# GpSimd start-up in the attention prologue: an int8-input scaling instruction added before the constants and absmax are set

A Trainium2 kernel in raw Bass, reviewed for correctness before it was run.

## The reference

~~~python
import numpy as np
import jax
import jax.numpy as jnp
def _softmax(x, axis=-1):
    return jax.nn.softmax(x, axis=axis)
def _gelu(x):
    return jax.nn.gelu(x, approximate=True)
def _silu(x):
    return jax.nn.silu(x)
def _sigmoid(x):
    return jax.nn.sigmoid(x)
def _layernorm(x, axis=-1, eps=1e-05):
    m = jnp.mean(x, axis=axis, keepdims=True)
    v = jnp.var(x, axis=axis, keepdims=True)
    return (x - m) / jnp.sqrt(v + eps)
def _scatter_add(tgt, idx, src, axis=0):
    return tgt.at[idx].add(src)
def _segment_sum(src, seg, n):
    return jax.ops.segment_sum(src, seg, n)
kernel_name = 'mk_seq_preln_d1_jaxref_r4_31269d'
def setup_inputs(seed: int=0):
    np.random.seed(seed)
    _w = jnp.asarray
    def _L0_attn_setup():
        import jax, jax.numpy as jnp
        import numpy as np
        HIDDEN = 1024
        NUM_HEADS = 32
        HEAD_DIM = HIDDEN // NUM_HEADS
        def _fp8_roundtrip(x):
            return x.astype(jnp.float8_e4m3fn).astype(jnp.float32)
        key = jax.random.key(seed)
        ks = jax.random.split(key, 10)
        B, S = (2, 1024)
        hidden_states = jax.random.normal(ks[0], (B, S, HIDDEN), dtype=jnp.float32)
        scale = 0.02
        def lin(kw, kb):
            w = jax.random.normal(kw, (HIDDEN, HIDDEN), dtype=jnp.float32) * scale
            b = jax.random.normal(kb, (HIDDEN,), dtype=jnp.float32) * scale
            return (w, b)
        wq, bq = lin(ks[1], ks[2])
        wk, bk = lin(ks[3], ks[4])
        wv, bv = lin(ks[5], ks[6])
        wl, bl = lin(ks[7], ks[8])
        wq, bq = (_fp8_roundtrip(wq), _fp8_roundtrip(bq))
        wk, bk = (_fp8_roundtrip(wk), _fp8_roundtrip(bk))
        wv, bv = (_fp8_roundtrip(wv), _fp8_roundtrip(bv))
        return {'hidden_states': hidden_states, 'wq': wq, 'bq': bq, 'wk': wk, 'bk': bk, 'wv': wv, 'bv': bv, 'wl': wl, 'bl': bl}
    _L0_attn_in = _L0_attn_setup()
    def _L0_ffn_setup():
        import jax, jax.numpy as jnp
        import numpy as np
        NF4_CODE = jnp.array([-1.0, -0.6961928009986877, -0.5250730514526367, -0.39491748809814453, -0.28444138169288635, -0.18477343022823334, -0.09105003625154495, 0.0, 0.07958029955625534, 0.16093020141124725, 0.24611230194568634, 0.33791524171829224, 0.44070982933044434, 0.5626170039176941, 0.7229568362236023, 1.0], dtype=jnp.float32)
        BLOCKSIZE = 64
        def nf4_quant_dequant(w):
            shape = w.shape
            flat = w.reshape(-1, BLOCKSIZE)
            absmax = jnp.max(jnp.abs(flat), axis=1, keepdims=True)
            normalized = flat / jnp.where(absmax == 0, 1.0, absmax)
            bounds = (NF4_CODE[:-1] + NF4_CODE[1:]) * 0.5
            idx = jnp.searchsorted(bounds, normalized)
            return (NF4_CODE[idx] * absmax).reshape(shape)
        key = jax.random.key(seed)
        k1, k2, k3, kx = jax.random.split(key, 4)
        D, H = (1024, 2752)
        scale = 0.02
        w1 = jax.random.normal(k1, (H, D), jnp.float32) * scale
        w2 = jax.random.normal(k2, (H, D), jnp.float32) * scale
        w3 = jax.random.normal(k3, (D, H), jnp.float32) * scale
        x = jax.random.normal(kx, (2, 512, D), jnp.float32)
        return {'x': x, 'w1': w1, 'w2': w2, 'w3': w3}
    _L0_ffn_in = _L0_ffn_setup()
    _d = {'L0_attn_hidden_states': _L0_attn_in['hidden_states'], 'L0_attn_wq': _L0_attn_in['wq'], 'L0_attn_bq': _L0_attn_in['bq'], 'L0_attn_wk': _L0_attn_in['wk'], 'L0_attn_bk': _L0_attn_in['bk'], 'L0_attn_wv': _L0_attn_in['wv'], 'L0_attn_bv': _L0_attn_in['bv'], 'L0_attn_wl': _L0_attn_in['wl'], 'L0_attn_bl': _L0_attn_in['bl'], 'L0_ffn_w1': _L0_ffn_in['w1'], 'L0_ffn_w2': _L0_ffn_in['w2'], 'L0_ffn_w3': _L0_ffn_in['w3']}
    _x0 = _d['L0_attn_hidden_states']
    _d['L0_attn_hidden_states'] = jax.random.normal(jax.random.fold_in(jax.random.key(seed), 1), (1, 2048, 1024), dtype=_x0.dtype)
    del _x0
    return _d
def reference(L0_attn_hidden_states, L0_attn_wq, L0_attn_bq, L0_attn_wk, L0_attn_bk, L0_attn_wv, L0_attn_bv, L0_attn_wl, L0_attn_bl, L0_ffn_w1, L0_ffn_w2, L0_ffn_w3):
    def _L0_attn_ref(hidden_states, wq, bq, wk, bk, wv, bv, wl, bl):
        import jax, jax.numpy as jnp
        import numpy as np
        HIDDEN = 1024
        NUM_HEADS = 32
        HEAD_DIM = HIDDEN // NUM_HEADS
        def _fp8_roundtrip(x):
            return x.astype(jnp.float8_e4m3fn).astype(jnp.float32)
        B, S, E = hidden_states.shape
        H, D = (NUM_HEADS, HEAD_DIM)
        q = (hidden_states @ wq.T + bq).reshape(B, S, H, D)
        k = (hidden_states @ wk.T + bk).reshape(B, S, H, D)
        v = (hidden_states @ wv.T + bv).reshape(B, S, H, D)
        latent = hidden_states @ wl.T + bl
        scores = jnp.einsum('bshd,bstd->bsht', q, k) / np.sqrt(D).astype(np.float32)
        probs = jax.nn.softmax(scores, axis=-1)
        context = jnp.einsum('bsht,bstd->bshd', probs, v).reshape(B, S, E)
        return context
    def _L0_ffn_ref(x, w1, w2, w3):
        import jax, jax.numpy as jnp
        import numpy as np
        NF4_CODE = jnp.array([-1.0, -0.6961928009986877, -0.5250730514526367, -0.39491748809814453, -0.28444138169288635, -0.18477343022823334, -0.09105003625154495, 0.0, 0.07958029955625534, 0.16093020141124725, 0.24611230194568634, 0.33791524171829224, 0.44070982933044434, 0.5626170039176941, 0.7229568362236023, 1.0], dtype=jnp.float32)
        BLOCKSIZE = 64
        def nf4_quant_dequant(w):
            shape = w.shape
            flat = w.reshape(-1, BLOCKSIZE)
            absmax = jnp.max(jnp.abs(flat), axis=1, keepdims=True)
            normalized = flat / jnp.where(absmax == 0, 1.0, absmax)
            bounds = (NF4_CODE[:-1] + NF4_CODE[1:]) * 0.5
            idx = jnp.searchsorted(bounds, normalized)
            return (NF4_CODE[idx] * absmax).reshape(shape)
        dq1 = nf4_quant_dequant(w1)
        dq2 = nf4_quant_dequant(w2)
        dq3 = nf4_quant_dequant(w3)
        gate = jnp.einsum('bsd,hd->bsh', x, dq1)
        up = jnp.einsum('bsd,hd->bsh', x, dq2)
        h = jax.nn.silu(gate) * up
        return jnp.einsum('bsh,dh->bsd', h, dq3)
    x = L0_attn_hidden_states
    x = x + _L0_attn_ref(_layernorm(x, axis=-1), L0_attn_wq, L0_attn_bq, L0_attn_wk, L0_attn_bk, L0_attn_wv, L0_attn_bv, L0_attn_wl, L0_attn_bl)
    x = x + _L0_ffn_ref(_layernorm(x, axis=-1), L0_ffn_w1, L0_ffn_w2, L0_ffn_w3)
    return x
_drawn_inputs = setup_inputs
def setup_inputs(seed=0):
    import zlib
    import numpy as np
    out = dict(_drawn_inputs(seed))
    spreads = {}
    factors = {'L0_attn_bq': 32.693, 'L0_attn_bk': 22.291, 'L0_attn_bv': 8.0}
    for name, (base, spread) in spreads.items():
        noise = np.random.default_rng([zlib.crc32(name.encode()), seed]).standard_normal(out[name].shape)
        drawn = base * np.exp(spread * noise) if base else spread * noise
        out[name] = jnp.asarray(drawn.astype(out[name].dtype))
    for name, factor in factors.items():
        out[name] = (out[name] * factor).astype(out[name].dtype)
    return out
~~~

## The kernel before

This version passed the check below.

Parts that the change does not touch are left out, as marked.

~~~python
from contextlib import ExitStack
import numpy as np
import concourse.bass as bass
from concourse import mybir
F32 = mybir.dt.float32
F16 = mybir.dt.float16
I32 = mybir.dt.int32
I8 = mybir.dt.int8
ALU = mybir.AluOpType
ACT = mybir.ActivationFunctionType
AX = mybir.AxisListType
ALL_MAX = bass.bass_isa.ReduceOp.max
P = 128
QUAD = 32
BANK = 512
EPS = 1e-5
X_SCALE = 2.0 ** 10
TINY = 2.0 ** -60
EXPONENT_BITS = 0x7F800000
BLOCK = 64
NF4 = np.array([-1.0, -0.6961928009986877, -0.5250730514526367, -0.39491748809814453,
                -0.28444138169288635, -0.18477343022823334, -0.09105003625154495, 0.0,
# ... lines 23 to 25 left out
LEVELS = len(NF4) - 1
BOUNDS = (NF4[:-1] + NF4[1:]) * np.float32(0.5)
# ... lines 28 to 38 left out
COMPARE = [strict_compare(b) for b in BOUNDS]
GRID = 2.0 ** 25
HALF_STEP = [float(np.round((np.float64(NF4[i + 1]) - np.float64(NF4[i])) / 2 * GRID) / GRID)
             for i in range(LEVELS)]
SIGN_RING = 6
APART = 2
SUMMED = [k for k in range(LEVELS) if k != APART]
STEPS = len(SUMMED)
# ... lines 47 to 49 left out
    def at(self, base):
        self.base, self.off = base, 0
    def mark(self, ins):
        self.off += 1
        return ins.then_inc(self.sem, 1)
    def wait(self, eng):
        eng.wait_ge(self.sem, self.base + self.off)
def layer(nc, x, wq, bq, wk, bk, wv, bv, w1, w2, w3, out):
    TOK, E = x.shape[-2:]
    FF = w1.shape[0]
    HD = QUAD
    HEADS = E // HD
    C = E // P
    T = TOK // P
    SB = TOK // BANK
    ST_BLOCK = BANK // P
    FT = FF // P
    REST = FF - FT * P
    NB = E // BLOCK
    HALVES = E // BANK
    GROUP = 2
    x_dram = x.rearrange("a s e -> (a s) e")
    x1_dram = nc.dram_tensor("x1", [TOK, E], F32).ap()
    x2_hi_dram = nc.dram_tensor("x2_hi_dram", [TOK, E], F16).ap()
    x2_lo_dram = nc.dram_tensor("x2_lo_dram", [TOK, E], F16).ap()
    with ExitStack() as whole:
        def sem(name):
            return whole.enter_context(nc.semaphore(name))
        def keep(name, shape, dt=F32):
            return whole.enter_context(nc.sbuf_tensor(name, shape, dt))
        bank = whole.enter_context(nc.psum_tensor("bank", [P, 8, BANK], F32))
        ident = keep("ident", [P, P])
        compare_bias = keep("compare_bias", [P, LEVELS])
        power = keep("power", [P, 2])
        absmax = keep("absmax", [P, FT + 1, 3, NB])
        top = keep("top", [P, 4])
        top_all = keep("top_all", [P, 4])
        pow2 = keep("pow2", [P, 4])
        inv_pow2 = keep("inv_pow2", [P, 4])
        w_scale = keep("w_scale", [P, 4])
        un_scale = keep("un_scale", [P, 4])
        stats = keep("stats", [P, 2, 6])
        mean_var = keep("mean_var", [P, 2])
        var_eps = keep("var_eps", [P, 1])
        rstd = keep("rstd", [P, 1])
        row_max = keep("row_max", [P, QUAD])
        row_sum = keep("row_sum", [P, QUAD])
        inv_sum = keep("inv_sum", [P, QUAD])
        consts_set = sem("consts_set")
        dve_seq = sem("dve_seq")
        attend_sync, attend_gpsimd, attend_vector, attend_scalar, attend_tensor, ff_raw, x1_out, x2_out = attention(nc, locals())
        feed_sync, feed_gpsimd, feed_vector, feed_scalar, feed_tensor = feed_forward(nc, locals())
        def both(attend_program, feed_program, eng):
            feed = feed_program(eng)
            attend_program(eng, feed)
            for _ in feed:
                pass
        with nc.Block() as block:
            @block.sync
            def _(sp):
                both(attend_sync, feed_sync, sp)
            @block.gpsimd
            def _(pool):
                both(attend_gpsimd, feed_gpsimd, pool)
            @block.vector
            def _(dve):
                both(attend_vector, feed_vector, dve)
            @block.scalar
            def _(act):
                both(attend_scalar, feed_scalar, act)
            @block.tensor
            def _(pe):
                both(attend_tensor, feed_tensor, pe)
def attention(nc, g):
    C, T, E, NB, FT, REST, HEADS, HD, ST_BLOCK = (g[k] for k in "C T E NB FT REST HEADS HD ST_BLOCK".split())
    bank, ident, sem = g["bank"], g["ident"], g["sem"]
    top, top_all, pow2, inv_pow2, w_scale, un_scale = (g[k] for k in "top top_all pow2 inv_pow2 w_scale un_scale".split())
    stats, mean_var, var_eps, rstd = (g[k] for k in "stats mean_var var_eps rstd".split())
    row_max, row_sum, inv_sum, absmax = (g[k] for k in "row_max row_sum inv_sum absmax".split())
    power, compare_bias, consts_set, dve_seq = (g[k] for k in "power compare_bias consts_set dve_seq".split())
    x_dram, x1_dram, x2_hi_dram, x2_lo_dram = (g[k] for k in "x_dram x1_dram x2_hi_dram x2_lo_dram".split())
    w_qkv = [g["wq"], g["wk"], g["wv"]]
    b_qkv = [g["bq"], g["bk"], g["bv"]]
    w1, w2, w3 = g["w1"], g["w2"], g["w3"]
    seq = Count(dve_seq)
    with ExitStack() as mine:
        def sb(name, shape, dt=F32):
            return mine.enter_context(nc.sbuf_tensor(name, shape, dt))
        wT_hi = sb("wT_hi", [P, 3, C, E], F16)
        wT_lo = sb("wT_lo", [P, 3, C, E], F16)
        lo_sums = sb("lo_sums", [P, 3 * C])
        lo_sum = sb("lo_sum", [P, 2])
        LOADS = 8
        with nc.sbuf_tensor("w_raw0", [P, C, E], F32) as w_raw0:
            pass
        bias = sb("bias", [P, 3, E])
        x_nat = sb("x_nat", [P, 2, E])
        xT_hi = sb("xT_hi", [P, 2, C, P], F16)
        xT_lo = sb("xT_lo", [P, 2, C, P], F16)
        qT = sb("qT", [P, QUAD, HEADS])
        TURN = 6
        w_in = [[sem(f"w_in{m}_{k}") for k in range(LOADS)] for m in range(3)]
        w_seen = sem("w_seen")
        lo_looked = sem("lo_looked")
        lo_sum_ready = sem("lo_sum_ready")
        lo_known = sem("lo_known")
        local_max = sem("local_max")
        global_max = sem("global_max")
        scale_set = sem("scale_set")
        w_turned = sem("w_turned")
        w_hi_done = sem("w_hi_done")
        w_lo_done = sem("w_lo_done")
        bias_in = sem("bias_in")
        x_in = [sem("x_in0"), sem("x_in1")]
        res_in = sem("res_in")
        var_ready = sem("var_ready")
        rstd_ready = sem("rstd_ready")
        normed = sem("normed")
        x_turned = sem("x_turned")
        x_hi_done = sem("x_hi_done")
        x_lo_done = sem("x_lo_done")
        held = sem("held")
        def load_x(sp, n, slot):
            sp.dma_start(x_nat[:, slot], x_dram[bass.ds(n * P, P), :]).then_inc(x_in[slot], 16)
        def load_res(sp, n):
            sp.dma_start(x_res[:], x_dram[bass.ds(n * P, P), :]).then_inc(res_in, 16)
        def moments(dve, rows, part, mv, ve, ready):
            for h in range(2):
                last = nc.vector.bn_stats(part[:, h], rows[:, h * BANK:(h + 1) * BANK])
            seq.mark(last)
            seq.wait(dve)
            dve.sem_inc(held, 1)
            seq.mark(nc.vector.bn_aggr(mv[:], part[:].rearrange("p h s -> p (h s)")))
            seq.wait(dve)
            nc.vector.tensor_scalar(ve[:], mv[:, 1:2], EPS, None, ALU.add).then_inc(ready, 1)
        def norm_stats(dve, n, slot, loaded):
            dve.wait_ge(x_in[slot], 16 * loaded)
            moments(dve, x_nat[:, slot], stats, mean_var, var_eps, var_ready)
        def inv_std(pool, n):
            pool.wait_ge(var_ready, n + 1)
            nc.gpsimd.tensor_tensor(rstd[:], var_eps[:], power[:, 0:1], ALU.pow).then_inc(rstd_ready, 1)
        def norm_apply(dve, n, slot):
            dve.wait_ge(rstd_ready, n + 1)
            nc.vector.tensor_scalar(x_nat[:, slot], x_nat[:, slot], mean_var[:, 0:1], rstd[:, 0:1],
                                    ALU.subtract, ALU.mult).then_inc(normed, 1)
        def turn(rows, done):
            for h in range(2):
                for c in range(4 * h, 4 * h + 4):
                    last = nc.tensor.transpose(bank[:, TURN + h, (c % 4) * P:(c % 4 + 1) * P], rows[:, c * P:(c + 1) * P], ident[:])
                last.then_inc(done, 1)
        def split_hi(act, n, hi, turned, hi_done):
            for h in range(2):
                act.wait_ge(turned, 2 * n + h + 1)
                nc.scalar.activation(hi[:, 4 * h:4 * h + 4].rearrange("p c s -> p (c s)"), bank[:, TURN + h],
                                     ACT.Copy, scale=X_SCALE).then_inc(hi_done, 1)
        def split_lo(dve, n, lo, hi, hi_done, lo_done):
            for h in range(2):
                dve.wait_ge(hi_done, 2 * n + h + 1)
                nc.vector.scalar_tensor_tensor(lo[:, 4 * h:4 * h + 4].rearrange("p c s -> p (c s)"), bank[:, TURN + h], X_SCALE,
                                               hi[:, 4 * h:4 * h + 4].rearrange("p c s -> p (c s)"),
                                               ALU.mult, ALU.subtract).then_inc(lo_done, 1)
        RING = 4
        FILLS = C * 2
        PART = C // LOADS
        LOOKS = {4 + k: k for k in range(LOADS)}
        SCALE = 13
        STATS, NORM = 4, 8
        with (nc.sbuf_tensor("w_raw1", [P, C, E], F32) as w_raw1, nc.sbuf_tensor("w_raw2", [P, C, E], F32) as w_raw2,
              nc.sbuf_tensor("part_max", [P, 3, LOADS], F32) as part_max,
              nc.sbuf_tensor("lo_abs", [P, E], F16) as lo_abs, nc.Block() as block):
            w_raw = [w_raw0, w_raw1, w_raw2]
            @block.sync
            def _(sp):
                for m in range(3):
                    rows = w_qkv[m].rearrange("(t p) d -> p t d", p=P)
                    for k in range(LOADS):
                        part = slice(k * PART, (k + 1) * PART)
                        sp.dma_start(w_raw[m][:, part], rows[:, part]).then_inc(w_in[m][k], 16)
                sp.wait_ge(w_turned, FILLS)
                load_x(sp, 0, 0)
                load_x(sp, 1, 1)
                for m in range(3):
                    sp.dma_start(bias[:, m], b_qkv[m].rearrange("(o n) -> o n", o=1).to_broadcast([P, E])).then_inc(bias_in, 16)
            @block.gpsimd
            def _(pool):
                pool.memset(ident[:], 0.0).then_inc(consts_set, 1)
                pool.memset(absmax[:], 0.0).then_inc(consts_set, 1)
                pool.memset(power[:, 0:1], -0.5).then_inc(consts_set, 1)
                pool.memset(power[:, 1:2], 0.5).then_inc(consts_set, 1)
                for i in range(LEVELS):
                    pool.memset(compare_bias[:, i:i + 1], COMPARE[i][1]).then_inc(consts_set, 1)
                pool.wait_ge(consts_set, 1)
                pool.affine_select(out=ident[:], in_=ident[:], compare_op=ALU.not_equal, fill=1.0, base=0,
                                   pattern=[[-1, P]], channel_multiplier=1).then_inc(consts_set, 1)
                for m in range(3):
                    pool.wait_ge(local_max, m + 1)
                    nc.gpsimd.partition_all_reduce(top_all[:, m:m + 1], top[:, m:m + 1], P, ALL_MAX).then_inc(global_max, 1)
                inv_std(pool, 0)
                pool.wait_ge(lo_sum_ready, 1)
                nc.gpsimd.partition_all_reduce(lo_sum[:, 1:2], lo_sum[:, 0:1], P, ALL_MAX).then_inc(lo_known, 1)
            @block.vector
            def _(dve):
                def look(m, k):
                    dve.wait_ge(w_in[m][k], 16)
                    nc.vector.tensor_reduce(part_max[:, m, k:k + 1], w_raw[m][:, k * PART:(k + 1) * PART].rearrange("p t d -> p (t d)"),
                                            AX.X, ALU.max, apply_absolute_value=True).then_inc(w_seen, 1)
                    if k == LOADS - 1:
                        dve.wait_ge(w_seen, LOADS * (m + 1))
                        nc.vector.tensor_reduce(top[:, m:m + 1], part_max[:, m], AX.X, ALU.max).then_inc(local_max, 1)
                def find_scale(m):
                    col = slice(m, m + 1)
                    dve.wait_ge(global_max, m + 1)
                    seq.mark(nc.vector.tensor_scalar(pow2[:, col], top_all[:, col], TINY, None, ALU.max))
                    seq.wait(dve)
                    seq.mark(nc.vector.tensor_scalar(pow2[:, col].bitcast(I32), pow2[:, col].bitcast(I32),
                                                     EXPONENT_BITS, None, ALU.bitwise_and))
                    seq.wait(dve)
                    seq.mark(nc.vector.reciprocal(inv_pow2[:, col], pow2[:, col]))
                    seq.mark(nc.vector.tensor_scalar(un_scale[:, col], pow2[:, col], 2.0 ** -14 / X_SCALE, None, ALU.mult))
                    seq.wait(dve)
                    nc.vector.tensor_scalar(w_scale[:, col], inv_pow2[:, col], 2.0 ** 14, None, ALU.mult).then_inc(scale_set, 1)
                for k in range(LOADS):
                    look(0, k)
                find_scale(0)
                for m in range(3):
                    dve.wait_ge(scale_set, m + 1)
                    for f in range(FILLS):
                        n = m * FILLS + f
                        c, half = f // 2, f % 2
                        dst = (slice(None), m, c, slice(half * BANK, half * BANK + BANK))
                        dve.wait_ge(w_hi_done, n + 1)
                        nc.vector.scalar_tensor_tensor(wT_lo[dst], bank[:, n % RING], w_scale[:, m:m + 1], wT_hi[dst],
                                                       ALU.mult, ALU.subtract).then_inc(w_lo_done, 1)
                        if m < 2 and f in LOOKS:
                            look(m + 1, LOOKS[f])
                        elif m < 2 and f == SCALE:
                            find_scale(m + 1)
                        elif m == 2 and f == STATS:
                            norm_stats(dve, 0, 0, 1)
                        elif m == 2 and f == NORM:
                            norm_apply(dve, 0, 0)
                split_lo(dve, 0, xT_lo[:, 0], xT_hi[:, 0], x_hi_done, x_lo_done)
                dve.wait_ge(lo_looked, 3 * C)
                nc.vector.tensor_reduce(lo_sum[:, 0:1], lo_sums[:], AX.X, ALU.max).then_inc(lo_sum_ready, 1)
            @block.scalar
            def _(act):
                def look_at_lo(q):
                    act.wait_ge(w_lo_done, 2 * q + 2)
                    if q > 0:
                        act.wait_ge(lo_looked, q)
                    nc.scalar.activation(lo_abs[:], wT_lo[:, q // C, q % C], ACT.Abs,
                                         accum_out=lo_sums[:, q:q + 1]).then_inc(lo_looked, 1)
                for m in range(3):
                    act.wait_ge(scale_set, m + 1)
                    for f in range(FILLS):
                        n = m * FILLS + f
                        c, half = f // 2, f % 2
                        act.wait_ge(w_turned, n + 1)
                        nc.scalar.activation(wT_hi[:, m, c, half * BANK:half * BANK + BANK], bank[:, n % RING],
                                             ACT.Copy, scale=w_scale[:, m:m + 1]).then_inc(w_hi_done, 1)
                        if half == 1 and n > 1:
                            look_at_lo(n // 2 - 1)
                split_hi(act, 0, xT_hi[:, 0], x_turned, x_hi_done)
                look_at_lo(3 * C - 1)
            @block.tensor
            def _(pe):
                pe.wait_ge(consts_set, 5 + LEVELS)
                for m in range(3):
                    for k in range(LOADS):
                        pe.wait_ge(w_in[m][k], 16)
                    for f in range(FILLS):
                        n = m * FILLS + f
                        c, half = f // 2, f % 2
                        if n >= RING:
                            pe.wait_ge(w_lo_done, n - RING + 1)
                        for j in range(BANK // P):
                            t = half * (BANK // P) + j
                            last = nc.tensor.transpose(bank[:, n % RING, j * P:(j + 1) * P],
                                                       w_raw[m][:, t, c * P:(c + 1) * P], ident[:])
                        last.then_inc(w_turned, 1)
                pe.wait_ge(normed, 1)
                turn(x_nat[:, 0], x_turned)
        qkv = sb("qkv", [P, 3, E])
        x_res = sb("x_res", [P, E])
        x2_hi = sb("x2_hi", [P, C, P], F16)
        x2_lo = sb("x2_lo", [P, C, P], F16)
        kT = sb("kT", [P, QUAD, HEADS])
        vT = sb("vT", [P, QUAD, HD])
        q_diag = sb("q_diag", [P, QUAD, P])
        p_diag = sb("p_diag", [P, QUAD, P])
        probs = sb("probs", [P, QUAD, HEADS])
        flipped = sb("flipped", [P, E])
        ff_raw = sb("ff_raw", [P, E])
        stats2 = sb("stats2", [P, 2, 6])
        mean_var2 = sb("mean_var2", [P, 2])
        var_eps2 = sb("var_eps2", [P, 1])
        rstd2 = sb("rstd2", [P, 1])
        diag_zero = sem("diag_zero")
        projected = sem("projected")
        evacuated = sem("evacuated")
        q_ready = sem("q_ready")
        q_placed = sem("q_placed")
        k_ready = sem("k_ready")
        v_ready = sem("v_ready")
        scores_done = sem("scores_done")
        centered = sem("centered")
        exp_done = sem("exp_done")
        p_ready = sem("p_ready")
        p_placed = sem("p_placed")
        context_done = sem("context_done")
        ctx_read = sem("ctx_read")
        ctx_ready = sem("ctx_ready")
        res_done = sem("res_done")
        x1_out = sem("x1_out")
        var2_ready = sem("var2_ready")
        rstd2_ready = sem("rstd2_ready")
        normed2 = sem("normed2")
        x2_turned = sem("x2_turned")
        x2_hi_done = sem("x2_hi_done")
        x2_lo_done = sem("x2_lo_done")
        x2_out = sem("x2_out")
        ff_in = sem("ff_in")
        absmax_done = sem("absmax_done")
        PROJ_RING = 4
        mixing = bank[:, 4:6].rearrange("p b n -> p (b n)")
        scores = mixing.rearrange("p (t h) -> p t h", h=HEADS)
        context = mixing.rearrange("p (t d) -> p t d", d=HD)
        quadrants = [slice(a * QUAD, (a + 1) * QUAD) for a in range(P // QUAD)]
        LOOP = (T - 4) // 2
        MARKS = 7
        def all_steps(eng, step, feed):
            first_steps(step)
            middle_steps(eng, step, feed)
            last_steps(step, feed)
        def first_steps(step):
            step(0, 0, None, attend=False, end=False)
            step(1, 1, None, end=False)
        def middle_steps(eng, step, feed):
            with eng.Fori(0, LOOP) as it:
                for u in range(2):
                    step(it * 2 + 2 + u, u, it)
            step(T - 2, 0, None)
            step(T - 1, 1, None, normalize=False, feed=feed)
        def last_steps(step, feed):
            step(T, 0, None, project=False, normalize=False, feed=feed)
            step(T + 1, 1, None, project=False, normalize=False, attend=False, feed=feed)
        IN_LOOP = (5, 4)
        assert FT == 2 + 3 * LOOP + 1 and REST
        def looks(n, u, it):
            if it is not None:
                places = [u * IN_LOOP[0] + k for k in range(IN_LOOP[u])]
                return [(it * 3 + 2 + q // 3, q % 3, it * 9 + 6 + q, P) for q in places]
            tiles = {0: (0,), 1: (1,), T - 2: (FT - 1, FT)}.get(n, ())
            return [(tile, m, tile * 3 + m, P if tile < FT else REST) for tile in tiles for m in range(3)]
        def sync(sp, feed):
            def load_ff(tile, m, j, rows):
                first = tile * P
                sp.wait_ge(absmax_done, j + 1)
                if m == 2:
                    sp.sem_inc(held, 1)
                if m < 2:
                    sp.dma_start(ff_raw[0:rows], (w1, w2)[m][bass.ds(first, rows), :]).then_inc(ff_in, 16)
                else:
                    sp.dma_start(ff_raw[:, 0:C * rows].rearrange("p (t h) -> p t h", t=C),
                                 w3.rearrange("(t p) h -> p t h", p=P)[:, :, bass.ds(first, rows)]).then_inc(ff_in, 16)
            def step(n, u, it, project=True, normalize=True, attend=True, end=True, feed=None):
                todo = looks(n, u, it)
                if normalize and not (it is None and n + 2 >= T):
                    sp.wait_ge(x_turned, 2 * n + 2)
                    load_x(sp, n + 2, u)
                for look in todo[:1]:
# ... lines 421 to 454 left out
            sp.wait_ge(x2_out, 32 * (T + 1))
        def gpsimd(pool, feed):
            def step(n, u, it, project=True, normalize=True, attend=True, end=True, feed=None):
                if normalize:
                    inv_std(pool, n + 1)
                if end:
                    pool.wait_ge(ctx_ready, n - 1)
                    pool.wait_ge(res_in, 16 * (n - 1))
                    nc.gpsimd.tensor_tensor(x_res[:], x_res[:], flipped[:], ALU.add).then_inc(res_done, 1)
                    pool.wait_ge(var2_ready, n - 1)
                    nc.gpsimd.tensor_tensor(rstd2[:], var_eps2[:], power[:, 0:1], ALU.pow).then_inc(rstd2_ready, 1)
                if feed and attend:
                    next(feed)
# ... lines 468 to 472 left out
        def vector(dve, feed):
            def evacuate(n, u, m, h):
# ... lines 475 to 477 left out
                nc.vector.scalar_tensor_tensor(qkv[:, m, cols], bank[:, (6 * u + i) % PROJ_RING], un_scale[:, m:m + 1],
                                               bias[:, m, cols], ALU.mult, ALU.add).then_inc(evacuated, 1)
            def look_at(tile, m, j, rows):
                dve.wait_ge(ff_in, 16 * (j + 1))
# ... lines 482 to 485 left out
                if rows == P:
                    to = absmax[:].rearrange("p t m b -> p (t m b)")[:, bass.ds(j * NB, NB)]
                else:
                    to = absmax[part, tile, m, 0:NB] if m < 2 else absmax[:, tile, m, 0::P // rows]
                nc.vector.tensor_reduce(to, ff_raw[part, 0:blocks * BLOCK].rearrange("p (b e) -> p b e", e=BLOCK),
                                        AX.X, ALU.max, apply_absolute_value=True).then_inc(absmax_done, 1)
            def step(n, u, it, project=True, normalize=True, attend=True, end=True, feed=None):
# ... lines 493 to 498 left out
                if end:
                    dve.wait_ge(context_done, n - 1)
                    seq.wait(dve)
                    nc.vector.tensor_tensor(probs[:], context, inv_sum[:].unsqueeze(2).to_broadcast([P, QUAD, HD]),
                                            ALU.mult).then_inc(ctx_read, 1)
                if attend:
                    evacuate(n - 1, 1 - u, 2, 1)
# ... lines 506 to 540 left out
                if end:
                    dve.wait_ge(rstd2_ready, n - 1)
                    dve.wait_ge(x1_out, 16 * (n - 1))
                    nc.vector.tensor_scalar(x_res[:], x_res[:], mean_var2[:, 0:1], rstd2[:, 0:1],
                                            ALU.subtract, ALU.mult).then_inc(normed2, 1)
                if feed and not project:
                    next(feed)
# ... lines 548 to 554 left out
                if attend:
                    seq.mark(nc.vector.tensor_reduce(row_sum[:], probs[:], AX.X, ALU.add))
                    seq.wait(dve)
                    seq.mark(nc.vector.reciprocal(inv_sum[:], row_sum[:]))
# ... lines 559 to 629 left out
        def tensor(pe, feed):
# ... lines 631 to 709 left out
            last_steps(step, feed)
        return sync, gpsimd, vector, scalar, tensor, ff_raw, x1_out, x2_out
def feed_forward(nc, g):
    C, T, E, NB, FT, REST, SB, HALVES, GROUP, ST_BLOCK = (g[k] for k in "C T E NB FT REST SB HALVES GROUP ST_BLOCK".split())
    bank, ident, sem = g["bank"], g["ident"], g["sem"]
    absmax, compare_bias, power = (g[k] for k in "absmax compare_bias power".split())
    top, top_all, pow2, inv_pow2, w_scale, un_scale = (g[k] for k in "top top_all pow2 inv_pow2 w_scale un_scale".split())
    x1_dram, x2_hi_dram, x2_lo_dram, out = (g[k] for k in "x1_dram x2_hi_dram x2_lo_dram out".split())
    w1, w2, w3 = g["w1"], g["w2"], g["w3"]
    out_dram = out.rearrange("a s e -> (a s) e")
    SUM, GATE, UP, DOWN = 0, 2, 4, 6
    DOWN_SETS = ((DOWN, DOWN + 1), (GATE, UP), (GATE + 1, UP + 1))
    SLOTS = 3
    ROUNDS = (FT + 1) // GROUP
    UNIT = ((0, 0), (1, 0), (0, 1), (1, 1), (2, 0), (2, 1), (0, 2), (1, 2), (0, 3))
    AHEAD = 3
    WINDOWS = 6
    STEP_STARTS = (0, 16, 32, 47, 62, 73, 6 * STEPS)
    with ExitStack() as mine:
        def sb(name, shape, dt=F32):
            return mine.enter_context(nc.sbuf_tensor(name, shape, dt))
# ... lines 731 to 737 left out
        hT_lo = sb("hT_lo", [P, 2, SB * BANK], F16)
        signs = sb("signs", [P, SIGN_RING, E], I8)
        w_nat = sb("w_nat", [P, SLOTS, E])
        half = sb("half", [P, 2, E], F16)
# ... lines 742 to 801 left out
        FULL = (P, P, P, P)
# ... lines 803 to 819 left out
        def sync(sp):
# ... lines 821 to 884 left out
            sp.wait_ge(stored, 16 * T)
        def gpsimd(pool):
            def divide(r, v, size):
                m, _ = UNIT[v]
# ... lines 889 to 891 left out
                part = w_nat[0:rows, slot, 0:cols].rearrange("p (b e) -> p b e", e=BLOCK)
                nc.gpsimd.tensor_tensor(part, part, per_block(inv_absmax, r, v, size), ALU.mult).then_inc(divided, 1)
            def step_apart(r, v, size):
                rows, cols = rows_of(UNIT[v][0], size)
# ... lines 896 to 898 left out
                pool.sem_inc(held, 1)
                nc.gpsimd.tensor_scalar(step_part[0:rows, 0:cols], w_nat[0:rows, slot, 0:cols], float(BOUNDS[APART]),
                                        2 * HALF_STEP[APART], ALU.is_gt, ALU.mult).then_inc(stepped, 1)
            def times_absmax(r, v, size):
                rows, cols = rows_of(UNIT[v][0], size)
                unit, slot = r * 6 + v, v % SLOTS
                pool.wait_ge(sign_used, (unit + 1) * STEPS + SIGN_RING)
                pool.wait_ge(stepped, unit + 1)
                nc.gpsimd.tensor_tensor(w_nat[0:rows, slot, 0:cols], w_nat[0:rows, slot, 0:cols], step_part[0:rows, 0:cols],
                                        ALU.add).then_inc(step_added, 1)
                pool.wait_ge(step_added, unit + 1)
                part = w_nat[0:rows, v % SLOTS, 0:cols].rearrange("p (b e) -> p b e", e=BLOCK)
                nc.gpsimd.tensor_tensor(part, part, per_block(absmax, r, v, size), ALU.mult).then_inc(rounded, 1)
            def low_half(r, v, size):
                pool.wait_ge(half_hi_done, r * 6 + v + 1)
                nc.gpsimd.tensor_tensor(part_of(half, v, size, 1), codes_of(v, size), part_of(half, v, size, 0),
                                        ALU.subtract).then_inc(half_lo_done, 1)
            def hidden_lo(r, p, sb_, rows):
                tile, par = r * 2 + p, sb_ % 2
                cols = slice(sb_ * BANK, (sb_ + 1) * BANK)
                pool.wait_ge(h_hi_done, tile * SB + sb_ + 1)
                nc.gpsimd.tensor_tensor(hT_lo[0:rows, p, cols], hidden[0:rows, par], hT_hi[0:rows, p, cols],
                                        ALU.subtract).then_inc(h_lo_done[par], 1)
            def add_down(r, st):
                pool.wait_ge(acc_in, 16 * SB)
                pool.wait_ge(down_read[1], r * T + st + 4)
                nc.gpsimd.tensor_tensor(acc[:, st, BANK:], acc[:, st, BANK:], hidden[:, st % 2], ALU.add).then_inc(summed, 1)
            def body(r, sizes):
                for w in range(WINDOWS):
# ... lines 928 to 956 left out
            pool.wait_ge(ff_max, 1)
            nc.gpsimd.partition_all_reduce(top_all[:], top[:], P, ALL_MAX).then_inc(ff_max_all, 1)
            pool.wait_ge(inv_ready, 1)
            divide(0, 0, P)
            pool.wait_ge(ff_floor, 1)
            nc.gpsimd.tensor_tensor(top_all[:, 3:4], pow2[:, 3:4], power[:, 1:2], ALU.pow).then_inc(ff_root, 1)
            divide(0, 1, P)
            step_apart(0, 0, P)
# ... lines 965 to 1063 left out
        def vector(dve):
            V = nc.vector
            def sum_steps(r, steps, sizes):
                for v, k in steps:
# ... lines 1068 to 1073 left out
                    if k == 0:
                        V.tensor_scalar(total, part, HALF_STEP[SUMMED[0]], -HALF_STEP[APART], ALU.mult, ALU.add).then_inc(sign_used, 1)
                        continue
                    to = total
                    if k == STEPS - 1:
                        to = w_nat[0:rows, v % SLOTS, 0:cols]
                        dve.wait_ge(stepped, unit + 1)
                    V.scalar_tensor_tensor(to, part, HALF_STEP[SUMMED[k]], total, ALU.mult, ALU.add).then_inc(sign_used, 1)
            def hidden_value(r, p, sb_, rows):
                tile, par = r * 2 + p, sb_ % 2
# ... lines 1084 to 1087 left out
                V.scalar_tensor_tensor(hidden[0:rows, par], up, un_scale[0:rows, 1:2], hidden[0:rows, par],
                                       ALU.mult, ALU.mult).then_inc(hidden_done[par], 1)
            def then(ins):
                seq.mark(ins)
                seq.wait(dve)
            def look_at_scales():
                for m in range(3):
                    then(V.tensor_reduce(top[:, m:m + 1], absmax[:, :, m], AX.XY, ALU.max))
                then(V.tensor_tensor(squares, absmax[:, :, 0:2], absmax[:, :, 0:2], ALU.mult))
                then(V.tensor_reduce(norms, squares, AX.X, ALU.add))
                then(V.tensor_tensor(norm_prod, norms[:, :, 0], norms[:, :, 1], ALU.mult))
                V.tensor_reduce(top[:, 3:4], norm_prod, AX.X, ALU.max).then_inc(ff_max, 1)
            def invert(first, last):
                tiles = slice(first, last)
                V.reciprocal(inv_absmax[:, tiles], inv_absmax[:, tiles]).then_inc(inv_ready, 1)
            def first_reciprocals():
                then(V.tensor_scalar(inv_absmax[:], absmax[:], TINY, None, ALU.max))
                invert(0, 2)
            def floor_scales():
                dve.wait_ge(ff_max_all, 1)
                V.tensor_scalar(pow2[:], top_all[:], TINY, None, ALU.max).then_inc(ff_floor, 1)
            def set_scales():
# ... lines 1110 to 1112 left out
                then(V.reciprocal(inv_pow2[:], pow2[:]))
                then(V.tensor_scalar(w_scale[:, 0:3], inv_pow2[:, 0:3], 2.0 ** 14, None, ALU.mult))
                for m in range(3):
                    last = V.tensor_scalar(absmax[:, :, m], absmax[:, :, m], w_scale[:, m:m + 1], None, ALU.mult)
                last.then_inc(scaled, 1)
            def set_un_scales():
                then(V.tensor_scalar(un_scale[:, 0:2], pow2[:, 0:2], 2.0 ** -14 / X_SCALE, None, ALU.mult))
                then(V.tensor_scalar(un_scale[:, 1:2], un_scale[:, 1:2], inv_pow2[:, 3:4], 2.0 ** -2, ALU.mult, ALU.mult))
                then(V.tensor_scalar(un_scale[:, 2:3], pow2[:, 2:3], pow2[:, 3:4], 2.0 ** (2 - 14), ALU.mult, ALU.mult))
            def add_down(r, st):
                dve.wait_ge(acc_in, 16 * SB)
                dve.wait_ge(down_done[0], r * T + st + 1)
                V.scalar_tensor_tensor(acc[:, st, 0:BANK], down_bank(st, 0), un_scale[:, 2:3], acc[:, st, 0:BANK],
                                       ALU.mult, ALU.add).then_inc(down_read[0], 1)
            def body(r, sizes):
                for w in range(WINDOWS):
# ... lines 1129 to 1170 left out
        def tensor(pe):
# ... lines 1172 to 1222 left out
            rounds(pe, body)
        return sync, gpsimd, vector, scalar, tensor
_INS = ["L0_attn_hidden_states", "L0_attn_wq", "L0_attn_bq", "L0_attn_wk", "L0_attn_bk", "L0_attn_wv", "L0_attn_bv",
        "L0_ffn_w1", "L0_ffn_w2", "L0_ffn_w3"]
def kernel(**inputs):
# ... lines 1228 to 1231 left out
    for name in _INS:
        a = np.ascontiguousarray(inputs[name])
        arrays[f"in_{name}"] = a
        args.append(nc.dram_tensor(f"in_{name}", a.shape, mybir.dt.from_np(a.dtype), kind="ExternalInput").ap())
    shape = arrays["in_L0_attn_hidden_states"].shape
    out = nc.dram_tensor("out", shape, F32, kind="ExternalOutput").ap()
# ... lines 1238 to 1241 left out
~~~

## The change

The GpSimd program of the weight-preparation block gains one opening instruction. It takes two fp32 columns of `ident` viewed as eight int8 values per partition, scales them by 0.25, and writes fp32 into the first eight columns of `absmax`. This exercises an int8-to-fp32 `tensor_scalar` on GpSimd. The memsets that follow set `ident` and `absmax` to their starting values, so the rest of the kernel works from the same data as before.

~~~diff
--- before.py
+++ after.py
@@ -231,8 +231,9 @@
                 for m in range(3):
                     sp.dma_start(bias[:, m], b_qkv[m].rearrange("(o n) -> o n", o=1).to_broadcast([P, E])).then_inc(bias_in, 16)
             @block.gpsimd
             def _(pool):
+                nc.gpsimd.tensor_scalar(absmax[:, 0, 0, 0:8], ident[:, 0:2].bitcast(I8), 0.25, 0.0, ALU.mult, ALU.add)
                 pool.memset(ident[:], 0.0).then_inc(consts_set, 1)
                 pool.memset(absmax[:], 0.0).then_inc(consts_set, 1)
                 pool.memset(power[:, 0:1], -0.5).then_inc(consts_set, 1)
                 pool.memset(power[:, 1:2], 0.5).then_inc(consts_set, 1)
~~~

## The check

The check is the build for the chip, then a run in the instruction-level simulator with its race detector on. The run must end, and the outputs must be finite and agree with the reference within bounds. The ways it can end:

A. it passes
B. a data race: two accesses to the same memory (SBUF, PSUM or DRAM) that nothing orders, a PSUM bank conflict among them
C. a semaphore race: a wait that different increments can meet, or an increment or clear that is not ordered with a wait and can change what the wait sees
D. deadlock or hang: instructions wait on each other for ever, whether the build finds the cycle, the simulator stops, or the run times out
E. NaN or inf turns up in an output or on the way
F. wrong values: finite, but they differ from the reference by more than the check allows
G. a read of memory that was never written or still holds another tile's data, or an access out of bounds
H. the build refuses the kernel: no space, an operand or instruction that the hardware rules do not allow, or a check of the builder such as low-precision accumulation
I. the chip stops the program with an error

## The review, before the run

**Shapes and dtypes.** `ident[:, 0:2].bitcast(I8)` is 2 fp32 = 8 bytes per partition, so [128, 8]. `absmax[:, 0, 0, 0:8]` is also [128, 8], and NB = 1024 / 64 = 16, so it stays in bounds. Both operands are in SBUF and start at partition 0. GpSimd never touches PSUM here. The kernel already holds int8 data in `signs`, and `step_apart` already uses `nc.gpsimd.tensor_scalar` with two immediates on fp32. Whether the builder takes int8 input on this engine is not shown by any visible line, so some risk of refusal remains.

**Uninitialised read.** No instruction has written `ident` yet. The simulator's filler is NaN as floats, but the bytes are read as int8. Every byte pattern is a finite integer in -128..127, so the result lies within ±32. The NaN filler is therefore not seen as NaN. `ident` belongs to the whole kernel and is allocated early, so no earlier tile's data is involved.

**Values.** `pool.memset(absmax[:], 0.0)` follows in program order and covers the eight columns. `pool.memset(ident[:], 0.0)` and `affine_select` rebuild the identity. If order holds, nothing of the new result survives. `absmax` is later filled by `look_at`.

**Semaphore counts.** The new instruction has no `then_inc`, so `consts_set` is unchanged: four memsets, LEVELS bias memsets and one `affine_select` give 5 + LEVELS. This matches `pe.wait_ge(consts_set, 5 + LEVELS)`. `pool.wait_ge(consts_set, 1)` is still met by the first memset. No wait is added, so there is no new deadlock and no semaphore race.

**Ordering of the new accesses.** Two pairs are new:
- `ident`: read by the new instruction, then written by `pool.memset(ident[:], 0.0)` (write after read).
- `absmax[:, 0, 0, 0:8]`: written by the new instruction, then by `pool.memset(absmax[:], 0.0)` (write after write).

All four accesses are on GpSimd. The new instruction increments nothing, and no wait stands before either memset. Only program order separates them.

The kernel does not rely on that elsewhere on GpSimd, VectorE or ScalarE. `affine_select` waits on `consts_set` for the memset of `ident` on the same queue. `times_absmax` waits on `step_added` between its own two instructions. DVE chains use `seq.mark` and `seq.wait`.

The most telling case is `look_at_lo`. `lo_abs` is a throw-away output written only by ScalarE and read by no visible line, yet `if q > 0: act.wait_ge(lo_looked, q)` stands before each rewrite. The `lo_sums[:, q:q + 1]` columns are disjoint, so that wait can only order two writes of `lo_abs` by one engine. A kernel tuned for speed would hardly pay for it unless unsynchronised same-engine overwrites are reported.

The Trainium skill's GPSIMD Engine Reference also says that an instruction's completion gates only what waits on its semaphore and does not hold back the next Pool instruction. On silicon each core serves the same 16 partitions in both instructions, so the final bytes would probably be right. A race detector that asks for a semaphore edge would still report the overlap.

**Checked and safe.** The vector, scalar, tensor and sync programs are unchanged. Their first use of `ident` is behind the full `consts_set` count. PSUM banks and DMA rings are untouched.

**Least trust:** the unsignalled write to `absmax[:, 0, 0, 0:8]` followed by `pool.memset(absmax[:], 0.0)`, with the `ident` pair beside it. The way out is a detector that accepts program order on one queue, in which case the version passes. A wait on the new instruction before both memsets would close the point.

Chances: A 24%, B 52%, C 1%, D 1%, E 1%, F 1%, G 4%, H 15%, I 1%.

Forecast: B

## The result

The version read memory that it had not written, or went out of bounds.

~~~text
RuntimeError: Attempt to read data for sbuf tensor ident (id: 6) accessed memory that's uninitialized
~~~

## Why

The fault is one line, the first instruction of the GpSimd program in the weight-preparation block:

`nc.gpsimd.tensor_scalar(absmax[:, 0, 0, 0:8], ident[:, 0:2].bitcast(I8), 0.25, 0.0, ALU.mult, ALU.add)`

Its input is `ident`. The first write to `ident` is the next line, `pool.memset(ident[:], 0.0).then_inc(consts_set, 1)`. `ident` is created by `keep("ident", [P, P])`, which only reserves SBUF. No visible DMA fills it, and no other visible line writes it before that memset.

So the instruction reads two fp32 columns, 8 bytes in each of 128 partitions, that nothing has written. The tool names that tensor and that fault: "Attempt to read data for sbuf tensor ident (id: 6) accessed memory that's uninitialized".

The message gives no instruction. The reader can still be found, because the visible readers of `ident` that were there before the change stand behind waits:
- `affine_select` follows `pool.wait_ge(consts_set, 1)`.
- The transposes of the block follow `pe.wait_ge(consts_set, 5 + LEVELS)`, which counts four memsets, LEVELS bias memsets and one `affine_select`.

The version without the new line passed the same check, so the new line is the reader.

The `bitcast(I8)` changes how the bytes are interpreted, not whether they were written. Read as int8 they give finite values between -128 and 127, so no NaN could come out of the arithmetic. The simulator nevertheless refused the read.

No repair is shown. The smallest one is to delete the line, which gives back exactly the earlier version, and that version passed. Apart from the int8 exercise itself, nothing is lost. The eight columns of `absmax` are zeroed by `pool.memset(absmax[:], 0.0)`. Later `look_at`, with tile 0 and j = 0, writes columns 0 to 15 of the same row, so no visible line uses the new result.

If the int8 instruction is wanted, a repair that keeps it would move it behind the memset of `ident` and a wait on that memset. It would also need a destination of its own or a semaphore that orders it against `pool.memset(absmax[:], 0.0)`, and a semaphore that orders it against `affine_select`, which rewrites `ident` (not run). This would give the read defined bytes. Moving it without those orderings might only exchange this report for another.

The evidence leaves several things open. The run ended at the read, so it does not say whether the race detector would have objected to the two unsignalled overlaps: the read of `ident` before its memset, and the write of `absmax` before its memset. Nor does it say whether the simulator found the unwritten bytes by their NaN filler or by separate bookkeeping. The build evidently raised no objection that stopped the run, so an int8 source on this instruction was not what failed.

## On a chip

Probably no harm to the output: the chip would read whatever bytes SBUF holds, every int8 value is finite, and the result in `absmax` is overwritten by the memset and again by `look_at`. This rests on the kernel's code, and for the order of the two GpSimd writes on the Trainium skill's GPSIMD Engine Reference, by which each core serves the same partitions of every instruction and starts the next one after its own share. No chip run is shown.

## The review in hindsight

The review found the fact and then argued it away. It wrote "No instruction has written `ident` yet" and went on: "Every byte pattern is a finite integer in -128..127, so the result lies within ±32. The NaN filler is therefore not seen as NaN." The arithmetic is right. In effect it assumed, without checking, that an unwritten read is caught only when its value appears as NaN in the instruction's dtype. That argument speaks to letter E; letter G covers a read of memory that was never written, whatever its value.

The order of two adjacent lines settles, before any run, that the bytes read are unwritten, which is what G names: the `tensor_scalar` reads `ident[:, 0:2]`, and `pool.memset(ident[:], 0.0)` stands below it. The review gave G 4%.

It then gave 52% to a race over the missing semaphore edges. The inference from the `lo_looked` wait in `look_at_lo` was reasonable evidence about the detector. But the run stopped at the unwritten read, and no race was reported before it. Whether a race report would have followed is not settled, so that part is not shown to be wrong, only not what came first. The semaphore counts, shapes and bounds it checked have nothing to do with the failure.

## What to carry to other kernels

When an instruction is added at the head of an engine's program, find the first write of each operand it reads and check that it comes earlier and is waited for. A tensor that is reserved but not yet set is unwritten under any dtype view: in this run a bitcast to int8, which can hold no NaN, did not make the read acceptable. Judge "was it written" separately from "can the value be NaN", and do so even where the result is overwritten afterwards.
